# A change to a kernel

A Trainium2 kernel in raw Bass. Each change is traced through the code before it is run; then its result is given, and at the end why.

## The inputs

The reference program's inputs, by name, type and shape:

~~~text
L0_attn_x: float32 [1, 1024, 256]
L0_attn_wq: float32 [256, 256]
L0_attn_wk: float32 [256, 256]
L0_attn_wv: float32 [256, 256]
L0_attn_wo: float32 [256, 256]
L0_ffn_gate_weight: float32 [64, 256]
L0_ffn_w_gate: float32 [64, 256, 96]
L0_ffn_w_up: float32 [64, 256, 96]
L0_ffn_w_down: float32 [64, 96, 256]
~~~

## The kernel

This version passes the check below. Parts that the changes do not touch are left out, as marked.

~~~python
from contextlib import ExitStack
import concourse.bass as bass
from concourse import mybir
F32 = mybir.dt.float32
F32R = mybir.dt.float32r
BF16 = mybir.dt.bfloat16
I32 = mybir.dt.int32
U32 = mybir.dt.uint32
ALU = mybir.AluOpType
ACT = mybir.ActivationFunctionType
AX = mybir.AxisListType
P = 128
N = 1024
D = 256
NT = N // P
DC = D // P
H = 16
DK = D // H
HG = 4
# ... lines 20 to 22 left out
E = 64
K = 8
I = 96
W_ROW = DC * 2 * I
EXTRA = 32
# ... lines 28 to 33 stand in the diff
XROWS = N * K + 2 * P
SPILL_UNITS = 2 * P
TURN = 21
SPILL_TURNS = 3
# ... lines 38 to 43 left out
BOUNDED = "the table is made of experts clamped to E - 1"
B_BANKS, PV_BANK, A_BANKS = (0, 1, 2, 3), 4, (5, 6, 7)
RING, GU_BANKS, X_BANK, EXTRA_BANK = (0, 1, 2), (3, 4, 5), 6, 7
SPILL_BANK = GU_BANKS[2]
HALF = N // 2
# ... lines 49 to 56 left out
ROWS = P // 2
# ... lines 58 to 68 left out
def goal(g, step, j):
    at = (g * NS + step) * HG + j + 1
    points = [((a * NS + b) * HG + c, work) for (a, b, c), work in PACE]
    for (t, work), (u, more) in zip(points, points[1:]):
        if at <= u:
            return work + (more - work) * (at - t) // (u - t)
# ... lines 75 to 78 left out
NS = len(STEPS)
# ... lines 80 to 82 left out
def attention_order():
# ... lines 84 to 93 left out
    at, taken = {}, [0]
    def fill(key, share):
        here = at[key] = []
        while stream and (taken[0] < share or stream[0][0] == 0 or key[0] != "experts" and stream[0][1][0][-1] % 2 and stream[0][1][0][0] == "max"):
            work, units = stream.pop(0)
            taken[0] += work
# ... lines 100 to 104 left out
    for g in range(G):
        if g == BEFORE_EXPERTS:
            for m in range(E):
                fill(("experts", m), done + (G * WORK - done) * (m + 2) // E)
# ... lines 109 to 118 left out
    for step, last in enumerate(([], [("endpost", 2), ("endpost", 3)], [("endatt", 2), ("endatt", 3)], [("outp", 1, 2), ("outp", 1, 3)])):
        at[(G, step, 0)] = last
    return at
def ring_order():
    order = [("x", 0, 0), ("x", 0, 1)]
# ... lines 124 to 129 stand in the diff
    ctx = ExitStack()
    with ctx:
        def sb(name, shape, dt=F32):
            return ctx.enter_context(nc.sbuf_tensor(name, shape, dt))
        def sem(name):
            return ctx.enter_context(nc.semaphore(name))
        def dram(name, shape, dt=F32):
            return nc.dram_tensor(name, shape, dt).ap()
        WIN = 3 * D + E
# ... lines 139 to 145 left out
        w_out_sb = sb("w_out_sb", [P, DC, D])
        ident = sb("ident", [P, P])
# ... lines 148 to 152 left out
        mask_at = {at: sb(f"mask_at{at + ROWS}", [P, P], BF16) for at in (-ROWS, 0, ROWS)}
# ... lines 154 to 157 left out
        part = sb("part", [P, 1])
# ... lines 159 to 173 left out
        routing = sb("routing", [P, 3, NT * E])
        logits, slot_map, weight_map = (routing[:, a, :].rearrange("p (t e) -> p t e", e=E) for a in range(3))
        top_v = sb("top_v", [P, NT, K])
        chosen = sb("chosen", [P, NT, E], BF16)
# ... lines 178 to 181 left out
        expert_at = sb("expert_at", [P, E])
# ... lines 183 to 199 left out
        n_i = sb("n_i", [P, 2, E], I32)
        n_e = sb("n_e", [P, E])
        vectors = sb("vectors", [P, 4, E])
# ... lines 203 to 210 left out
        picked = scratch[:, 5 * SPILL_UNITS:6 * SPILL_UNITS].rearrange("p (v e) -> p v e", e=E)
# ... lines 212 to 217 left out
        def front_sb(name, shape, dt=F32):
            return front.enter_context(nc.sbuf_tensor(name, shape, dt))
        cos_sb = front_sb("cos_sb", [P, NT, DK])
        sin_sb = front_sb("sin_sb", [P, NT, DK])
        w_in_sb = front_sb("w_in_sb", [P, DC, WIN])
        xnT = front_sb("xnT", [P, DC, N])
# ... lines 224 to 229 left out
        g_first = sb("gate_up_first", [P, EG * W_ROW])
        at = [EG * W_ROW, EG * D, (EG + 1) * XR]
        wgu = [g_first[:, :], probs_flat[:, 0:at[0]]]
        wdn = [rows_sb[0][:, 0:EG * D], probs_flat[:, at[0]:at[0] + at[1]]]
        xe = [rows_sb[1][:, 0:(EG + 1) * XR], probs_flat[:, at[0] + at[1]:sum(at)]]
        xe = [b.rearrange("p (e d) -> p e d", d=XR) for b in xe]
        key_at, key_hi, key_lo, key_rest = (att_flat[:, a * NT * E:(a + 1) * NT * E].rearrange("p (t e) -> p t e", e=E)
                                            for a in range(4))
        def slot_of(g, take):
            return [take(f"{kind}{g}", [P, 2, 2, HALF], F32R) for kind in ("qz", "kz")]
# ... lines 240 to 244 left out
        work = sb("work", [P, 2 * 2 * HG * HALF])
        xT_size, y_size = EG * DC * CAP, EG * D
        xT = [work[:, b * xT_size:(b + 1) * xT_size].rearrange("p (e c n) -> p e c n", e=EG, c=DC) for b in range(2)]
        y_at = 2 * xT_size
        y_sb = [work[:, y_at + b * y_size:y_at + (b + 1) * y_size] for b in range(2)]
# ... lines 250 to 259 stand in the diff
        part_hi = third.enter_context(nc.sbuf_tensor("part_hi", [P, 2, 4, LUMP], F32R))
        part_lo = third.enter_context(nc.sbuf_tensor("part_lo", [P, 2, 4, LUMP], F32R))
        third.close()
        slot3 = slot_of(3, sb)
        qz = [slot0[0], slot1[0], slot2[0], slot3[0]]
        kz = [slot0[1], slot1[1], slot2[1], slot3[1]]
        ps = ctx.enter_context(nc.psum_tensor("ps", [P, 8, 512], F32))
# ... lines 267 to 325 left out
        s_wg = [sem(f"gate_up_loaded{b}") for b in range(2)]
# ... lines 327 to 329 left out
        s_Xx = sem("spare_transposed")
        s_Xe = [sem(f"pair_xT_ready{p}") for p in range(2)]
        s_Xxe = sem("spare_xT_ready")
        s_gu = sem("pair_gate_up")
# ... lines 334 to 339 stand in the diff
        s_yxe = sem("spare_result")
        s_ysc = [sem(f"results_scattered{b}") for b in range(2)]
        s_sX = sem("spill_transposed")
        s_sXe = sem("spill_xT_ready")
# ... lines 344 to 359 left out
        a_at = attention_order()
        a_order = [unit for units in a_at.values() for unit in units]
        a_no = {unit: n for n, unit in enumerate(a_order)}
        places = list(a_at)
        a_before = sum(len(a_at[key]) for key in places[:places.index(("experts", 0))])
        a_after = a_before + sum(len(a_at[("experts", m)]) for m in range(E))
        neg_order = [unit[1:] for unit in a_order if unit[0] == "neg"]
        negs_before = sum(unit[0] == "neg" for unit in a_order[:a_before])
        negs_of = [[unit[1:] for m in range(n * EG, (n + 1) * EG) for unit in a_at[("experts", m)] if unit[0] == "neg"]
                   for n in range(NG)]
# ... lines 370 to 372 left out
        def a_bank(unit):
            return ps[:, bank_of[a_no[unit]], :]
# ... lines 375 to 378 left out
        def head_tile(slots, g, j, tile_no):
            c, t = divmod(tile_no, CT)
# ... lines 381 to 384 left out
        def ring_bank(kind, n, p):
            return ps[:, RING[ring_no[(kind, n, p)] % len(RING)], :]
        def wait_ring(eng, kind, n, p):
            turn = ring_no[(kind, n, p)] - len(RING)
            if turn >= 0:
# ... lines 390 to 396 stand in the diff
                    with eng.Fori(0, TURN) as u:
                        body(turn * TURN + u + (1 - TURN))
        def load_more(eng):
            return eng.value_load(steps_i[0:1, 0:1], min_val=0, max_val=SPILL_TURNS)
        block = ctx.enter_context(nc.Block())
        @block.sync
        def _(sp):
# ... lines 404 to 416 left out
            def stage(g, c):
                n = slice(c * HALF, (c + 1) * HALF)
                f = g * HG * DK
                k_parts, q_parts = (qk_parts[at:at + HG * DK, :, n] for at in (D + f, f))
# ... lines 421 to 440 left out
            def load_gate_up(n):
                sp.dma_start(wgu[n % 2], w_gu[n].rearrange("p e w -> p (e w)")).then_inc(s_wg[n % 2], 16)
            def load_down(n):
                sp.dma_start(wdn[n % 2][0:I, :], w_down[n].rearrange("i e d -> i (e d)")).then_inc(s_wd[n % 2], 16)
# ... lines 445 to 449 left out
            def load_rows(n):
                b = n % 2
                at = registers(first_i[0:1, n * EG:(n + 1) * EG], N * K)
                for e in range(EG):
                    sp.dma_start(xe[b][:, e, :], xd[bass.ds(at[e], P), :]).then_inc(s_xm[b], 16)
                for e in range(EG):
                    sp.dma_start(xe[b][e * EXTRA:(e + 1) * EXTRA, EG, :],
                                 xd[bass.ds(at[e] + P, EXTRA), :]).then_inc(s_xx[b], 16)
# ... lines 458 to 480 left out
            def load_spill(s):
                v = registers(table_gi[0:1, bass.ds(s * EG, EG), :], N * K)
                for e in range(EG):
                    n, i = (nc.s_assert_within(v[3 * e + a], 0, top, skip_runtime_bounds_check_because=BOUNDED)
                            for a, top in ((0, NG - 1), (1, EG - 1)))
                    sp.dma_start(wgu[0][:, e * W_ROW:(e + 1) * W_ROW],
                                 w_gu[bass.ds(n, 1), :, bass.ds(i, 1), :].rearrange("a p b w -> (a p) (b w)"),
                                 ).then_inc(s_spill, 16)
                    sp.dma_start(wdn[0][0:I, e * D:(e + 1) * D],
                                 w_down[bass.ds(n, 1), :, bass.ds(i, 1), :].rearrange("a p b w -> (a p) (b w)"),
                                 ).then_inc(s_spill, 16)
# ... lines 492 to 498 stand in the diff
                    sp.wait_ge(s_X, 2)
                    sp.wait_ge(s_Xx, 1)
                    sp.wait_ge(s_dst, 2)
                    load_rows(2)
                if n + 1 < NG:
# ... lines 504 to 506 left out
                if n + 3 < NG:
                    load_rows(n + 3)
                sp.wait_ge(s_dn, 2 * n + 2)
                sp.wait_ge(s_dnx, n + 1)
                if n + 2 < NG:
                    load_down(n + 2)
                if n == NG - 2:
# ... lines 514 to 523 left out
            for b in range(2):
                sp.wait_ge(s_ysc[b], 16 * (EG + 1) * NG // 2)
# ... lines 526 to 533 left out
        def _(pool):
# ... lines 535 to 540 left out
            link(pool.memset(ident[:, :], 0.0))
            pool.affine_select(out=ident[:, :], in_=ident[:, :], compare_op=ALU.not_equal, fill=1.0, base=0,
# ... lines 543 to 545 left out
            for n, (lo, hi) in enumerate(zip(LN_BATCHES, LN_BATCHES[1:])):
# ... lines 547 to 551 left out
            def constants(n):
# ... lines 553 to 567 left out
                if n == 1:
                    pool.memset(ones_r[:, :].bitcast(F32), 1.0).then_inc(s_const, 1)
                    for at in (-ROWS, ROWS):
                        link(pool.memset(one_at[at][:, :], 0.0))
                        pool.affine_select(out=one_at[at][:, :], in_=one_at[at][:, :], compare_op=ALU.not_equal, fill=1.0,
                                           base=-at, pattern=[[-1, P]], channel_multiplier=1).then_inc(s_const, 1)
# ... lines 574 to 592 left out
            for t in range(NT):
# ... lines 594 to 596 left out
                pool.tensor_tensor(qk_rot[:, t % 2, :], rope_c[:, t % 2, :], rope_s[:, t % 2, :],
                                   ALU.add).then_inc(s_rot, 1)
# ... lines 599 to 602 left out
            pool.tensor_tensor(key_at, chosen[:, :, :], by_expert_at, ALU.mult).then_inc(s_key, 1)
            pool.wait_ge(s_e, 1)
            pool.tensor_tensor(weight_map[:, :, :], weight_map[:, :, :], chosen[:, :, :], ALU.mult).then_inc(s_key, 1)
            pool.wait_ge(s_key, 2)
            pool.tensor_tensor(key_hi, key_at, weight_map[:, :, :], ALU.add).then_inc(s_key, 1)
# ... lines 608 to 650 left out
        def _(act):
# ... lines 652 to 656 left out
            def xT_out(t):
                act.wait_ge(s_xT, t + 1)
                act.activation(xnT[:, :, t * P:(t + 1) * P],
                               ps[:, t % 2, 0:DC * P].rearrange("p (c n) -> p c n", n=P), ACT.Copy).then_inc(s_xTe, 1)
            def v_out(t):
                act.wait_ge(s_projv, t + 1)
                bank = ps[:, 4 + t % 2, :]
                act.activation(logits[:, t, :], bank[:, D:D + E], ACT.Copy)
                act.activation(v_aug[:, t, :, 0:DK], bank[:, 0:D].rearrange("p (h c) -> p h c", c=DK),
                               ACT.Copy).then_inc(s_vlog, 1)
            def hi_out(t):
# ... lines 668 to 671 left out
                act.activation(part_hi[:, m % 2, :, t % 2 * P:(t % 2 + 1) * P],
                               ps[:, 6 + t % 2, :].rearrange("p (b n) -> p b n", n=P), ACT.Copy).then_inc(s_hi, 1)
            xT_out(0)
            for t in range(NT):
# ... lines 676 to 680 left out
                act.activation(rows_twin[:, t, 0:D], rows[:, t, 0:D], ACT.Copy).then_inc(s_twin, 1)
# ... lines 682 to 684 left out
            def exps(g, step, j):
# ... lines 686 to 692 left out
                act.activation(probs[:, turn % 4, j, here], ps[:, B_BANKS[n % len(B_BANKS)], here],
                               ACT.Exp, scale=DK ** -0.5).then_inc(s_be, 1)
            def att_out(g, c):
                act.wait_ge(s_pv, g * NS + (CT if c == 0 else NS))
                if g >= 1:
                    act.wait_ge(s_ap, a_no[("post", g - 1, c)] + 1)
# ... lines 699 to 709 stand in the diff
            def result(n, p):
                b = n % 2
                act.wait_ge(s_dn, n * 2 + p + 1)
                if p == 0:
# ... lines 714 to 717 left out
                for e in range(2):
                    i = 2 * p + e
                    last = act.activation(y_sb[b][:, i * D:(i + 1) * D], bank[:, e * D:(e + 1) * D], ACT.Copy,
                                          scale=w_slot[:, n % 4, i:i + 1])
                last.then_inc(s_ye, 1)
            def spare_result(n):
                act.wait_ge(s_dnx, n + 1)
                act.activation(yx_sb[n % 2], ps[:, EXTRA_BANK, D:2 * D], ACT.Copy,
                               scale=w_slot[:, n % 4, EG:EG + 1]).then_inc(s_yxe, 1)
            def spill_group(s):
                act.wait_ge(s_sgu, s + 1)
                act.activation(spill_th, ps[0:I, SPILL_BANK, 0:2 * EG * EXTRA].rearrange("p (e w n) -> p e w n", e=EG, w=2)
                               [:, :, 0, :], ACT.Tanh, scale=0.5).then_inc(s_sth, 1)
# ... lines 731 to 735 left out
                if isinstance(s, int):
                    act.wait_ge(s_ysc[0], 16 * (EG + 1) * NG // 2)
                else:
                    act.wait_ge(s_ssc, s * 16)
                act.activation(yx_sb[0], ps[:, EXTRA_BANK, D:2 * D], ACT.Copy,
                               scale=w_slot[:, 0, EG:EG + 1]).then_inc(s_sye, 1)
# ... lines 742 to 752 stand in the diff
                more = load_more(act)
                spill_group(0)
                loop_groups(act, more, spill_group)
            for g in range(G):
                if g == BEFORE_EXPERTS:
                    att_out(g - 1, 1)
                    experts()
# ... lines 760 to 769 left out
            for m in range(2):
                here = slice(m * 2 * P, (m + 1) * 2 * P)
                act.activation(att_raw[:, HALF + m * 2 * P:HALF + (m + 1) * 2 * P], ps[:, PV_BANK, here],
                               ACT.Copy).then_inc(s_acc, 1)
        @block.tensor
        def _(pe):
            def x_transpose(t):
# ... lines 777 to 779 left out
                for c in range(DC):
                    last = pe.transpose(ps[:, t % 2, c * P:(c + 1) * P], rows[:, t, c * P:(c + 1) * P], ident[:, :])
                last.then_inc(s_xT, 1)
            def project(t):
# ... lines 784 to 786 left out
                for c in range(DC):
                    last = pe.matmul(ps[:, 2 + t % 2, 0:2 * D], xnT[:, c, t * P:(t + 1) * P],
                                     w_in_sb[:, c, 0:2 * D], start=(c == 0), stop=(c == DC - 1))
                last.then_inc(s_proj, 1)
            def project_v(t):
                if t >= 2:
                    pe.wait_ge(s_vlog, t - 1)
                for c in range(DC):
                    last = pe.matmul(ps[:, 4 + t % 2, 0:WIN - 2 * D], xnT[:, c, t * P:(t + 1) * P],
                                     w_in_sb[:, c, 2 * D:WIN], start=(c == 0), stop=(c == DC - 1))
                last.then_inc(s_projv, 1)
            def qk_transpose(t):
# ... lines 799 to 801 left out
                for b in range(4):
                    last = pe.transpose(ps[:, 6 + t % 2, b * P:(b + 1) * P], qk_rot[:, t % 2, b * P:(b + 1) * P],
                                        ident[:, :])
# ... lines 805 to 836 left out
            def max_scores(g, i, u):
# ... lines 838 to 847 left out
                for a in range(len(heads)):
                    for w, bank in units:
                        j = a_units(i)[w][0][a]
                        last = pe.matmul(bank[:, a * width:(a + 1) * width], head_tile(qz, g, j, i),
                                         kz[g][head_rows(j), lo // HALF, j // 2, 0:width], start=(a == 0), stop=True,
                                         skip_group_check=True)
                        if not diagonal:
                            last.then_inc(s_ap, 1)
                if diagonal:
                    for part in range(2):
                        for w, bank in units:
                            row = a_units(i)[w][0][0] % 2
                            r = slice(row * ROWS, (row + 1) * ROWS)
                            at = (row - part) * ROWS
# ... lines 862 to 869 left out
            def neg_transpose(g, c):
# ... lines 871 to 875 left out
                pe.transpose(bank[0:HG * CT, 0:P], mx[:, g % 2, c, :, :].rearrange("p h i -> p (h i)"),
                             ident[:, :]).then_inc(s_ap, 1)
            def scores(g, step, pair):
# ... lines 879 to 894 left out
                if diagonal:
                    for part in range(2):
                        for h, j in enumerate(heads):
                            at = (h - part) * ROWS
                            width = (part + 1) * ROWS
                            last = pe.matmul(bank[h][:, a:a + width], one_at[at][head_rows(j), :],
                                             mask_at[at][head_rows(j), 0:width], start=False, stop=True,
                                             skip_group_check=True)
                            if part:
                                last.then_inc(s_bp, 1)
            def pv(g, step):
# ... lines 906 to 912 left out
                for j in range(HG):
                    last = pe.matmul(ps[VW * j:VW * j + VC, PV_BANK, here], v_aug[:, kt, g * HG + j, :],
                                     probs[:, (g * NS + step) % 4, j, here], start=False, stop=True,
                                     skip_group_check=True)
                last.then_inc(s_pv, 1)
            def post(g, q):
                bank = a_free(("post", g, q))
                pe.wait_ge(s_acc, 2 * g + q + 1)
                for t in range(4):
                    last = pe.transpose(bank[:, t * P:(t + 1) * P], att_raw[:, (4 * q + t) * P:(4 * q + t + 1) * P],
                                        ident[:, :])
                last.then_inc(s_ap, 1)
            def end_post(m):
                bank = a_free(("endpost", m))
                pe.wait_ge(s_acc, 2 * G - 2 + m)
                for t in range(2):
                    last = pe.transpose(bank[:, t * P:(t + 1) * P], att_raw[:, (2 * m + t) * P:(2 * m + t + 1) * P],
                                        ident[:, :])
                last.then_inc(s_ap, 1)
            def end_transposes(m):
                bank = a_free(("endatt", m))
                pe.wait_ge(s_att, 2 * G - 2 + m)
                for t in range(2):
                    last = pe.transpose(bank[:, t * P:(t + 1) * P], att[:, 2 * m + t, P:2 * P], ident[:, :])
# ... lines 937 to 943 left out
            def att_transposes(h, q):
                bank = a_free(("attq", h, q))
                pe.wait_ge(s_att, 2 * (2 * h + 1) + q + 1)
                for t in range(CT):
                    last = pe.transpose(bank[:, t * P:(t + 1) * P], att[:, q * CT + t, h * P:(h + 1) * P], ident[:, :])
# ... lines 949 to 956 left out
            def transpose_pair(n, p):
                if p == 0:
                    pe.wait_ge(s_xm[n % 2], 16 * EG * (n // 2 + 1))
                wait_ring(pe, "x", n, p)
                bank = ring_bank("x", n, p)
                for e in range(2):
                    for c in range(DC):
                        last = pe.transpose(bank[:, (2 * e + c) * P:(2 * e + c + 1) * P],
                                            xe[n % 2][:, 2 * p + e, c * P:(c + 1) * P], ident[:, :])
                last.then_inc(s_X, 1)
            def transpose_spare(n):
                pe.wait_ge(s_xx[n % 2], 16 * EG * (n // 2 + 1))
                if n >= 2:
                    pe.wait_ge(s_yxe, n - 1)
                for c in range(DC):
                    last = pe.transpose(ps[:, EXTRA_BANK, c * P:(c + 1) * P],
# ... lines 973 to 1013 stand in the diff
                for c in range(DC):
                    last = pe.transpose(ps[:, EXTRA_BANK, c * P:(c + 1) * P], xe[0][:, EG, c * P:(c + 1) * P], ident[:, :])
                last.then_inc(s_sX, 1)
                pe.wait_ge(s_sXe, s + 1)
                for e in range(EG):
                    for w in range(2):
                        at_bank = (2 * e + w) * EXTRA
                        for c in range(DC):
                            at = e * W_ROW + (2 * c + w) * I
                            last = pe.matmul(ps[0:I, SPILL_BANK, at_bank:at_bank + EXTRA], wgu[0][:, at:at + I],
                                             xT[0][:, e, c, P:CAP], start=(c == 0), stop=(c == DC - 1),
                                             skip_group_check=True)
                last.then_inc(s_sgu, 1)
                if isinstance(s, int):
                    pe.wait_ge(s_ye, 2 * NG)
# ... lines 1029 to 1032 left out
                for e in range(EG):
                    last = pe.matmul(ps[EXTRA * e:EXTRA * (e + 1), EXTRA_BANK, D:2 * D], spill_h[:, e, :],
                                     wdn[0][0:I, e * D:(e + 1) * D], start=True, stop=True, skip_group_check=True)
                last.then_inc(s_sdn, 1)
            def experts():
                pe.wait_ge(s_ad, a_before)
                transpose_pair(0, 0)
                transpose_pair(0, 1)
# ... lines 1041 to 1059 stand in the diff
                loop_groups(pe, more, spill_group)
                pe.wait_ge(s_sye, more * TURN + 1)
            make = {"max": max_scores, "neg": neg_transpose, "post": post, "table": spread_columns,
                    "attq": att_transposes, "outp": out_pair, "endpost": end_post, "endatt": end_transposes}
            pv_turns = [(g, step) for g in range(G) for step in range(NS)]
            for g, step, j in (key for key in places if key[0] != "experts"):
                if (g, step, j) == (BEFORE_EXPERTS, 0, 0):
                    pv(g - 1, NS - 1)
                    experts()
# ... lines 1069 to 1077 left out
                for kind, *what in a_at[(g, step, j)]:
                    make[kind](*what)
# ... lines 1080 to 1082 left out
        def _(dve):
# ... lines 1084 to 1088 left out
            def measure(t):
# ... lines 1090 to 1092 left out
                dve.tensor_scalar(var_eps[:, t:t + 1], moments[:, t, 1:2], EPS, None, ALU.add).then_inc(s_var, 1)
            def normalise(t):
                dve.wait_ge(s_rstd, sum(t >= border for border in LN_BATCHES))
                dve.tensor_scalar(rows[:, t, 0:D], x_sb[:, t, :], moments[:, t, 0:1], rstd[:, t:t + 1],
                                  ALU.subtract, ALU.mult).then_inc(s_xn, 1)
            def rotate(t):
# ... lines 1099 to 1102 left out
                qk = ps[:, 2 + t % 2, :].rearrange("p (h c) -> p h c", c=DK)
                def table(tab):
                    return tab[:, t, :].rearrange("p (a c) -> p a c", a=1).to_broadcast([P, heads, DK])
                dve.tensor_tensor(rope_c[:, t % 2, :].rearrange("p (h c) -> p h c", c=DK), qk, table(cos_sb),
                                  ALU.mult).then_inc(s_rope, 1)
                for odd in range(2):
                    dve.tensor_tensor(rope_s[:, t % 2, :].rearrange("p (h c) -> p h c", c=DK)[:, :, odd::2],
                                      qk[:, :, 1 - odd::2], table(sin_sb)[:, :, odd::2], ALU.mult).then_inc(s_rope, 1)
# ... lines 1111 to 1151 left out
            def count():
# ... lines 1153 to 1160 left out
            def find_slots():
                link(dve.tensor_tensor(slot_map[:, :, :], slot_map[:, :, :], chosen[:, :, :], ALU.mult))
                for t in range(NT):
                    dve.max(slot_f[:, t, :], slot_map[:, t, :]).then_inc(s_slotf, 1)
                    if t >= 1:
                        dve.wait_ge(s_slotf, t)
                        dve.tensor_scalar(slot_i[:, t - 1, :], slot_f[:, t - 1, :], -1.0, None, ALU.add).then_inc(s_sloti, 1)
                dve.wait_ge(s_slotf, NT)
                dve.tensor_scalar(slot_i[:, NT - 1, :], slot_f[:, NT - 1, :], -1.0, None, ALU.add).then_inc(s_sloti, 1)
            count()
            def weights():
# ... lines 1172 to 1187 left out
                dve.scalar_tensor_tensor(meta[:, :, :, 1], hi_f[:, :, :], 0.5,
                                         top_r[:, :].rearrange("p (t a) -> p t a", a=1).to_broadcast([P, NT, K]),
                                         ALU.mult, ALU.mult).then_inc(s_w, 1)
            def drops():
# ... lines 1192 to 1194 left out
                dve.tensor_scalar(first_i[0:1, :], first_row[0:1, :], -1.0, None, ALU.add).then_inc(s_first, 1)
                dve.tensor_scalar(drop[:, :, 0:EG], cnt[:, :].rearrange("p (n e) -> p n e", e=EG), part[:, 0:1], BIG,
                                  ALU.is_le, ALU.mult).then_inc(s_drop, 1)
                for e in range(EG):
                    q = slice(e * EXTRA, (e + 1) * EXTRA)
                    dve.tensor_scalar(drop[q, :, EG], cnt[q, e::EG], lane[q, 1:2], BIG,
                                      ALU.is_le, ALU.mult).then_inc(s_drop, 1)
# ... lines 1202 to 1226 left out
            def tables(q):
# ... lines 1228 to 1230 left out
                if q == 0:
# ... lines 1232 to 1235 left out
                    dve.tensor_tensor(table_gi[0:1, :, 2], bank[0:1, n:2 * n], unit_at[0:1, :], ALU.add).then_inc(s_table, 1)
# ... lines 1237 to 1257 left out
            def use_neg(g, c):
# ... lines 1259 to 1261 left out
                link(dve.tensor_scalar(neg_hi[:, g % 2, c, :], bank, -1.0, None, ALU.mult))
                dve.scalar_tensor_tensor(neg_lo[:, g % 2, c, :], bank, -1.0, neg_hi[:, g % 2, c, :].bitcast(F32),
                                         ALU.mult, ALU.subtract).then_inc(s_neg, 1)
                dve.wait_ge(s_neg, neg_order.index((g, c)) + 1)
                dve.sem_inc(s_ad, 1)
            def use_post(g, q):
# ... lines 1268 to 1271 left out
                dve.tensor_tensor(
# ... lines 1273 to 1275 left out
                    ALU.mult).then_inc(s_att, 1)
                dve.wait_ge(s_att, 2 * g + q + 1)
                dve.sem_inc(s_ad, 1)
            def use_end_post(m):
# ... lines 1280 to 1284 left out
                dve.tensor_tensor(
                    att[:, 2 * m:2 * m + 2, (G - 1) * HG * DK:G * HG * DK].rearrange("p t (h c) -> p t h c", c=DK),
                    bank[:, :, :, 0:DK], share.to_broadcast([P, 2, HG, DK]), ALU.mult).then_inc(s_att, 1)
# ... lines 1288 to 1299 left out
            def use_outp(h, m):
                unit = ("outp", h, m)
                dve.wait_ge(s_ap, a_no[unit] + 1)
                two = x_sb[:, 2 * m:2 * m + 2, :].rearrange("p t d -> p (t d)")
                dve.tensor_tensor(two, a_bank(unit), two, ALU.add).then_inc(s_res, 1)
                residuals[0] += 1
                dve.wait_ge(s_res, residuals[0])
# ... lines 1307 to 1330 stand in the diff
                if n == 0:
                    dve.wait_ge(s_drop, EG + 1)
                dve.wait_ge(s_xm[n % 2], 16 * EG * (n // 2 + 1))
                dve.wait_ge(s_xx[n % 2], 16 * EG * (n // 2 + 1))
                if n >= 4:
                    dve.wait_ge(s_ysc[n % 2], 16 * (EG + 1) * (n // 2 - 1))
                dve.tensor_tensor(dst[:, n % 4, :], xe[n % 2][:, :, ID], drop[:, n, :], ALU.add).then_inc(s_dst, 1)
                dve.tensor_copy(w_slot[:, n % 4, :], xe[n % 2][:, :, WEIGHT]).then_inc(s_dst, 1)
            def spill_group(s):
                dve.wait_ge(s_sX, s + 1)
                dve.tensor_copy(xT[0][:, :, :, P:CAP].rearrange("p e c n -> p c e n"),
                                ps[:, EXTRA_BANK, 0:D].rearrange("p (c e n) -> p c e n", c=DC, e=EG)).then_inc(s_sXe, 1)
                if isinstance(s, int):
                    dve.wait_ge(s_spill, SPILL_LOADS)
                    dve.wait_ge(s_ysc[0], 16 * (EG + 1) * NG // 2)
# ... lines 1346 to 1348 left out
                dve.tensor_tensor(dst[:, 0, EG:EG + 1], xe[0][:, EG, ID:ID + 1], drop_now[:, :], ALU.add).then_inc(s_sdst, 1)
                dve.tensor_copy(w_slot[:, 0, EG:EG + 1], xe[0][:, EG, WEIGHT:WEIGHT + 1]).then_inc(s_sdst, 1)
                dve.wait_ge(s_sth, s + 1)
                bank = ps[0:I, SPILL_BANK, 0:2 * EG * EXTRA].rearrange("p (e w n) -> p e w n", e=EG, w=2)
                if isinstance(s, int):
                    dve.wait_ge(s_dnx, NG)
                dve.scalar_tensor_tensor(spill_sg, spill_th, 1.0, bank[:, :, 0, :], ALU.add, ALU.mult).then_inc(s_ssg, 1)
                dve.wait_ge(s_ssg, s + 1)
                dve.tensor_tensor(spill_h, spill_sg, bank[:, :, 1, :], ALU.mult).then_inc(s_sh, 1)
            def experts():
                address(0)
# ... lines 1360 to 1373 stand in the diff
                loop_groups(dve, more, spill_group)
            def combine(t):
                dve.wait_ge(s_g[t % GBUFS], 16 * (t // GBUFS + 1))
                ranks = gathered[t % GBUFS]
                for half in (K // 2, K // 4):
                    link(dve.tensor_tensor(ranks[:, 0:half, :], ranks[:, 0:half, :], ranks[:, half:2 * half, :], ALU.add))
                dve.tensor_tensor(y_sum, ranks[:, 0, :], ranks[:, 1, :], ALU.add).then_inc(s_sum, 1)
                dve.wait_ge(s_sum, t + 1)
                dve.tensor_tensor(x_sb[:, t, :], x_sb[:, t, :], y_sum, ALU.add).then_inc(s_comb, 1)
# ... lines 1383 to 1385 left out
            use = {"attq": use_attq, "outp": use_outp, "endpost": use_end_post, "endatt": use_end_att, "table": tables, "max": use_max, "neg": use_neg, "post": use_post}
            for g, step, j in (key for key in places if key[0] != "experts"):
                if (g, step, j) == (BEFORE_EXPERTS, 0, 0):
                    experts()
# ... lines 1390 to 1392 left out
                for kind, *what in a_at[(g, step, j)]:
                    use[kind](*what)
# ... lines 1395 to 1398 left out
def kernel(**inputs):
# ... lines 1400 to 1412 left out
    gu = gu.reshape(NG, EG, DC, P, 2 * I).transpose(0, 3, 1, 2, 4).reshape(NG, P, EG, DC * 2 * I)
    down = a["L0_ffn_w_down"].reshape(NG, EG, I, D).transpose(0, 2, 1, 3)
# ... lines 1415 to 1420 left out
    args = [nc.dram_tensor(k, v.shape, mybir.dt.from_np(v.dtype), kind="ExternalInput").ap() for k, v in arrays.items()]
    out = nc.dram_tensor("out", (N, D), F32, kind="ExternalOutput").ap()
# ... lines 1423 to 1425 left out
~~~

## The check

Each version is built for the chip and then run in the instruction-level simulator with its race detector on. The run must end, and the outputs must be finite and agree with the reference within bounds. A version can fail by a data race, a semaphore race, a deadlock, NaN or inf, wrong values, a read of memory that it has not written, or a refusal by the build. The simulator fills memory that was never written with NaN and refuses most reads of bytes that still belong to an earlier tile.

## Change 1, to the kernel above

~~~diff
--- before.py
+++ after.py
@@ -28,6 +28,7 @@
 EXTRA_BITS = 5
 CAP = P + EXTRA
 EG = 4
+UNITS = 3
 NG = E // EG
 XR = 272
 ID, WEIGHT = D, D + 1
@@ -124,6 +125,7 @@
     for n in range(NG):
         for p in range(2):
             order += [("x", n + 1, p)] if n + 1 < NG else []
+        for p in range(2):
             order += [("y", n, p)]
     return order
 def build(nc, x, cos, sin, w_in, w_out, w_gu, w_down, out):
@@ -250,10 +252,13 @@
         yx_at = y_at + 2 * y_size
         yx_sb = [work[:, yx_at + b * D:yx_at + (b + 1) * D] for b in range(2)]
         h_at = yx_at + 2 * D
-        def hidden_part(n):
-            return work[0:I, h_at + n * CAP:h_at + (n + 1) * CAP]
-        th, sg, hh = [hidden_part(n) for n in (0, 1, 2)], [hidden_part(n) for n in (3, 4)], [hidden_part(5 + n) for n in range(EG)]
-        spill_th, spill_sg, spill_h = (work[0:I, h_at + (9 + a) * CAP:h_at + (9 + a) * CAP + EG * EXTRA]
+        hidden_at = [h_at + a for a in (0, 2 * I, 4 * I)]
+        th, sg, hs = ([work[:, at + a * (EG + 1) * I:at + a * (EG + 1) * I + size] for at, size in zip(hidden_at, (2 * I, 2 * I, I))]
+                      for a in range(3))
+        hT_at = h_at + 3 * (EG + 1) * I
+        hT = work[0:I, hT_at:hT_at + (EG + 1) * P].rearrange("p (e n) -> p e n", n=P)
+        spill_at = hT_at + (EG + 1) * P
+        spill_th, spill_sg, spill_h = (work[0:I, spill_at + a * P:spill_at + (a + 1) * P]
                                        .rearrange("p (e n) -> p e n", e=EG) for a in range(3))
         gathered = [work[:, b * K * D:(b + 1) * K * D].rearrange("p (k d) -> p k d", d=D) for b in range(GBUFS)]
         third = ExitStack()
@@ -334,6 +339,8 @@
         s_th = sem("pair_tanh")
         s_sg = sem("pair_silu")
         s_h = sem("pair_hidden")
+        s_hT = sem("hidden_transposed")
+        s_hTe = sem("hidden_columns_ready")
         s_dn = sem("pair_down")
         s_dnx = sem("spare_down")
         s_ye = sem("pair_result")
@@ -390,7 +397,21 @@
                 was, m, q = ring[turn]
                 eng.wait_ge(s_Xe[q], m + 1) if was == "x" else eng.wait_ge(s_ye, 2 * m + q + 1)
         def gate_up_bank(m):
-            return ps[0:I, GU_BANKS[m % len(GU_BANKS)], :]
+            n, k = divmod(m, UNITS)
+            return ps[:, GU_BANKS[k], 0:(2 * I if k == UNITS - 1 else 4 * I)]
+        def halves(k, both):
+            if k == UNITS - 1:
+                return both[:, 0:I], both[:, I:2 * I]
+            parts = both.rearrange("p (e w n) -> p e w n", e=2, w=2)
+            return parts[:, :, 0, :], parts[:, :, 1, :]
+        def unit_view(k, part):
+            return part if k == UNITS - 1 else part.rearrange("p (e n) -> p e n", e=2)
+        def hidden_columns(k):
+            if k == 0:
+                return ps[0:I, GU_BANKS[0]:GU_BANKS[1] + 1, 4 * I:4 * I + P]
+            if k == 1:
+                return ps[0:I, GU_BANKS[2], 2 * I:2 * I + 2 * P].rearrange("p (e n) -> p e n", n=P)
+            return ps[0:I, EXTRA_BANK:EXTRA_BANK + 1, 0:P]
         def loop_groups(eng, more, body):
             with eng.Fori(1, SPILL_TURNS + 1) as turn:
                 with eng.If(turn <= more):
@@ -492,7 +513,7 @@
                     sp.dma_start(xe[0][e * EXTRA:(e + 1) * EXTRA, EG, :],
                                  xd[bass.ds(v[3 * e + 2], EXTRA), :]).then_inc(s_spill, 16)
             for n in range(NG):
-                sp.wait_ge(s_gu, EG * (n + 1))
+                sp.wait_ge(s_gu, UNITS * (n + 1))
                 if n + 2 < NG:
                     load_gate_up(n + 2)
                 if n == 0:
@@ -699,11 +720,16 @@
                 act.activation(att_raw[:, c * HALF:(c + 1) * HALF], ps[:, PV_BANK, :], ACT.Copy).then_inc(s_acc, 1)
             def tanh(m):
                 act.wait_ge(s_gu, m + 1)
-                act.activation(th[m % 3], gate_up_bank(m)[:, 0:CAP], ACT.Tanh, scale=0.5).then_inc(s_th, 1)
+                k = m % UNITS
+                act.activation(unit_view(k, th[k]), halves(k, gate_up_bank(m))[0], ACT.Tanh, scale=0.5).then_inc(s_th, 1)
+            def hidden_out(n, k):
+                act.wait_ge(s_hT, n * UNITS + k + 1)
+                e, count = ((0, 2), (2, 2), (EG, 1))[k]
+                act.activation(hT[:, e:e + count, :], hidden_columns(k), ACT.Copy).then_inc(s_hTe, 1)
             def xT_pair(n):
                 act.wait_ge(s_X, n * 2 + 1)
                 if n >= 2:
-                    act.wait_ge(s_gu, EG * (n - 1))
+                    act.wait_ge(s_gu, UNITS * (n - 1))
                 act.activation(xT[n % 2][:, 0:2, :, 0:P],
                                ring_bank("x", n, 0).rearrange("p (e c n) -> p e c n", e=2, c=DC),
                                ACT.Copy).then_inc(s_Xe[0], 1)
@@ -742,11 +768,14 @@
             def experts():
                 xT_pair(0)
                 for n in range(NG):
-                    for e in range(EG):
-                        tanh(n * EG + e)
+                    for k in range(UNITS):
+                        tanh(n * UNITS + k)
                     if n + 1 < NG:
                         xT_pair(n + 1)
+                    hidden_out(n, 0)
+                    hidden_out(n, 1)
                     result(n, 0)
+                    hidden_out(n, 2)
                     result(n, 1)
                     spare_result(n)
                 act.wait_ge(s_table, 2)
@@ -973,41 +1002,55 @@
                                         xe[n % 2][:, EG, c * P:(c + 1) * P], ident[:, :])
                 last.then_inc(s_Xx, 1)
             def gate_up(m):
-                n, e = divmod(m, EG)
+                n, k = divmod(m, UNITS)
                 b = n % 2
-                if e in (0, 2):
-                    pe.wait_ge(s_Xe[e // 2], n + 1)
-                if e == 0:
+                if k == 0:
+                    pe.wait_ge(s_Xe[0], n + 1)
+                    pe.wait_ge(s_wg[b], 16 * (n // 2 + 1))
+                if k == 1:
+                    pe.wait_ge(s_Xe[1], n + 1)
+                if k == 2:
                     pe.wait_ge(s_Xxe, n + 1)
-                    pe.wait_ge(s_wg[b], 16 * (n // 2 + 1))
-                if m >= len(GU_BANKS):
-                    pe.wait_ge(s_h, m - len(GU_BANKS) + 1)
+                if n >= 1:
+                    pe.wait_ge(s_h, m - UNITS + 1)
                 bank = gate_up_bank(m)
-                for w in range(2):
-                    for c in range(DC):
-                        at = e * W_ROW + (2 * c + w) * I
-                        last = pe.matmul(bank[:, w * CAP:(w + 1) * CAP], wgu[b][:, at:at + I], xT[b][:, e, c, :],
-                                         start=(c == 0), stop=(c == DC - 1))
+                for c in range(DC):
+                    for e in range(EG) if k == UNITS - 1 else (2 * k, 2 * k + 1):
+                        at = e * W_ROW + 2 * c * I
+                        weights_of = wgu[b][:, at:at + 2 * I]
+                        if k == UNITS - 1:
+                            last = pe.matmul(bank[e * EXTRA:(e + 1) * EXTRA, :], xT[b][:, e, c, P:CAP], weights_of,
+                                             start=(c == 0), stop=(c == DC - 1), skip_group_check=True)
+                        else:
+                            last = pe.matmul(bank[:, e % 2 * 2 * I:(e % 2 + 1) * 2 * I], xT[b][:, e, c, 0:P], weights_of,
+                                             start=(c == 0), stop=(c == DC - 1), skip_group_check=True)
                 last.then_inc(s_gu, 1)
+            def hidden_transposes(n, k):
+                pe.wait_ge(s_h, n * UNITS + k + 1)
+                if k == UNITS - 1:
+                    pe.wait_ge(s_Xxe, min(n + 2, NG))
+                for e in range(1 if k == UNITS - 1 else 2):
+                    last = pe.transpose(hidden_columns(k)[:, e, :], hs[k][:, e * I:(e + 1) * I], ident[:, :])
+                last.then_inc(s_hT, 1)
             def down(n, p):
-                pe.wait_ge(s_h, n * EG + 2 * p + 2)
+                pe.wait_ge(s_hTe, n * UNITS + p + 1)
                 wait_ring(pe, "y", n, p)
                 bank = ring_bank("y", n, p)
                 for e in range(2):
-                    last = pe.matmul(bank[:, e * D:(e + 1) * D], hh[2 * p + e][:, 0:P],
+                    last = pe.matmul(bank[:, e * D:(e + 1) * D], hT[:, 2 * p + e, :],
                                      wdn[n % 2][0:I, (2 * p + e) * D:(2 * p + e + 1) * D], start=True, stop=True)
                 last.then_inc(s_dn, 1)
             def spare_down(n):
-                pe.wait_ge(s_Xxe, min(n + 2, NG))
+                pe.wait_ge(s_hTe, (n + 1) * UNITS)
                 for e in range(EG):
-                    last = pe.matmul(ps[EXTRA * e:EXTRA * (e + 1), EXTRA_BANK, D:2 * D], hh[e][:, P:CAP],
+                    last = pe.matmul(ps[EXTRA * e:EXTRA * (e + 1), EXTRA_BANK, D:2 * D], hT[:, EG, e * EXTRA:(e + 1) * EXTRA],
                                      wdn[n % 2][0:I, e * D:(e + 1) * D], start=True, stop=True, skip_group_check=True)
                 last.then_inc(s_dnx, 1)
             def spill_group(s):
                 if isinstance(s, int):
                     pe.wait_ge(s_spill, SPILL_LOADS)
                     pe.wait_ge(s_yxe, NG)
-                    pe.wait_ge(s_h, E)
+                    pe.wait_ge(s_h, UNITS * NG)
                 else:
                     pe.wait_ge(s_spill, s * (SPILL_LOADS + 16) + SPILL_LOADS)
                     pe.wait_ge(s_sye, s)
@@ -1041,19 +1084,27 @@
                 transpose_spare(0)
                 pe.wait_ge(s_acc, 2 * BEFORE_EXPERTS)
                 for n in range(NG):
-                    for m in range(n * EG, (n + 1) * EG):
-                        gate_up(m)
-                        for kind, *what in a_at[("experts", m)]:
-                            make[kind](*what)
+                    for k in range(UNITS):
+                        gate_up(n * UNITS + k)
+                        if k < 2:
+                            for kind, *what in a_at[("experts", n * EG + k)]:
+                                make[kind](*what)
                     if n + 1 < NG:
                         transpose_pair(n + 1, 0)
                         transpose_spare(n + 1)
+                    hidden_transposes(n, 0)
+                    if n + 1 < NG:
+                        transpose_pair(n + 1, 1)
+                    hidden_transposes(n, 1)
                     pe.wait_ge(s_wd[n % 2], 16 * (n // 2 + 1))
                     down(n, 0)
-                    if n + 1 < NG:
-                        transpose_pair(n + 1, 1)
+                    hidden_transposes(n, 2)
+                    for kind, *what in a_at[("experts", n * EG + 2)]:
+                        make[kind](*what)
                     down(n, 1)
                     spare_down(n)
+                    for kind, *what in a_at[("experts", n * EG + 3)]:
+                        make[kind](*what)
                 pe.wait_ge(s_table, 2)
                 more = load_more(pe)
                 spill_group(0)
@@ -1307,24 +1358,24 @@
                 dve.sem_inc(s_ad, 1)
             residuals = [0]
             def hidden(m):
+                n, k = divmod(m, UNITS)
                 dve.wait_ge(s_th, m + 1)
-                if m >= EG:
-                    dve.wait_ge(s_dn, 2 * (m // EG - 1) + m % EG // 2 + 1)
-                    dve.wait_ge(s_dnx, m // EG)
-                bank = gate_up_bank(m)
-                dve.scalar_tensor_tensor(sg[m % 2], th[m % 3], 1.0, bank[:, 0:CAP], ALU.add, ALU.mult).then_inc(s_sg, 1)
+                gate, up = halves(k, gate_up_bank(m))
+                dve.scalar_tensor_tensor(unit_view(k, sg[k]), unit_view(k, th[k]), 1.0, gate, ALU.add, ALU.mult).then_inc(s_sg, 1)
                 dve.wait_ge(s_sg, m + 1)
-                dve.tensor_tensor(hh[m % EG], sg[m % 2], bank[:, CAP:2 * CAP], ALU.mult).then_inc(s_h, 1)
+                if n >= 1:
+                    dve.wait_ge(s_hT, m - UNITS + 1)
+                dve.tensor_tensor(unit_view(k, hs[k]), unit_view(k, sg[k]), up, ALU.mult).then_inc(s_h, 1)
             def xT_pair(n):
                 dve.wait_ge(s_X, n * 2 + 2)
                 if n >= 2:
-                    dve.wait_ge(s_gu, EG * (n - 1))
+                    dve.wait_ge(s_gu, UNITS * (n - 1))
                 dve.tensor_copy(xT[n % 2][:, 2:4, :, 0:P], ring_bank("x", n, 1)
                                 .rearrange("p (e c n) -> p e c n", e=2, c=DC)).then_inc(s_Xe[1], 1)
             def xT_spare(n):
                 dve.wait_ge(s_Xx, n + 1)
                 if n >= 2:
-                    dve.wait_ge(s_gu, EG * (n - 1))
+                    dve.wait_ge(s_gu, UNITS * (n - 1))
                 dve.tensor_copy(xT[n % 2][:, :, :, P:CAP].rearrange("p e c n -> p c e n"),
                                 ps[:, EXTRA_BANK, 0:D].rearrange("p (c e n) -> p c e n", c=DC, e=EG)).then_inc(s_Xxe, 1)
             def address(n):
@@ -1360,14 +1411,19 @@
                 xT_pair(0)
                 xT_spare(0)
                 for n in range(NG):
-                    for m in range(n * EG, (n + 1) * EG):
-                        hidden(m)
-                        for kind, *what in a_at[("experts", m)]:
+                    for k in range(2):
+                        hidden(n * UNITS + k)
+                        for kind, *what in a_at[("experts", n * EG + k)]:
                             use[kind](*what)
                     if n + 1 < NG:
+                        xT_spare(n + 1)
+                    hidden(n * UNITS + 2)
+                    if n + 1 < NG:
                         address(n + 1)
-                        xT_spare(n + 1)
                         xT_pair(n + 1)
+                    for k in (2, 3):
+                        for kind, *what in a_at[("experts", n * EG + k)]:
+                            use[kind](*what)
                 dve.wait_ge(s_table, 2)
                 more = load_more(dve)
                 spill_group(0)
~~~

### Trace

1. Hunks in order.
 - `UNITS = 3`.
 - `ring_order`: per n, both x(n+1) turns come first, then both y(n) turns.
 - `work` layout: th, sg, hs become 128-partition tiles; hT is new and the spill tiles move.
 - New semaphores `s_hT` and `s_hTe`.
 - `gate_up_bank`, `halves`, `unit_view`, `hidden_columns`: banks 3, 4, 5, and bank 7 for the spare.
 - SP: `s_gu` threshold is UNITS*(n+1).
 - ACT: `tanh`, `hidden_out`, `xT_pair` and the loop.
 - PE: `gate_up`, `hidden_transposes`, `down`, `spare_down`, `spill_group`, the loop.
 - DVE: `hidden`, `xT_pair`, `xT_spare`, the loop.

2. Shapes. I = 96, so 2I = 192 and 4I = 384. Units 0 and 1 put [tokens, 384] in banks 3 and 4. Unit 2 puts [128, 192] in bank 5, 32 rows per expert. xT `[:, e, c, 0:P]` is the stationary operand, giving 128 output partitions. The moving weights at `e * W_ROW + 2*c*I` cover w = 0 and w = 1, matching the old `(2c+w)*I`. The spare output rows start at 0, 32, 64 and 96, which are legal column tiles.

3. Is accumulation safe with c outside e? In unit 0 the order is c0e0 start, c0e1 start, c1e0, c1e1. Both experts write partitions 0-127 of bank 3, in columns 0:192 and 192:384. The Trainium skill's PSUM page states that `first_mm` clears bits over the whole 2 KiB bank on the written quadrants.
 - c0e0 sets bits 0:192.
 - c0e1, with `start=(c == 0)`, clears all bits of the bank, overwrites 192:384 and sets those.
 - c1e0, with start False, finds bits 0:192 clear, so it overwrites and the c = 0 half of expert e0 is lost.
 - c1e1 finds its bits set and adds.
 Thus e0 of each pair keeps only half of the contraction.

4. Does anything close that? `range(EG) if k == UNITS - 1 else (2 * k, 2 * k + 1)` is the inner loop, so both experts' groups are open at once. `skip_group_check=True` disables the group check on this. The earlier code had c inside w, so each group finished before the next start. `max_scores` uses `start=(a == 0)`, consistent with this whole-bank clearing. For unit 2 the four experts lie in different quadrants, and groups in different quadrants are independent, so those sums are right.

5. Magnitude. For experts 4n and 4n+2, gate and up come from the second 128 of 256 input features. That changes th, sg and hs at order one for half of the experts' main rows. The values stay finite. No line recomputes them.

6. Earlier failures: data hazards on banks 3-5. `hidden_columns(0)` writes columns 384:512 of banks 3 and 4 after s_h reaches 3n+1. Bank 4 is also read by DVE for unit 1. Question: can the transpose into bank 4 meet DVE's `hidden(3n+1)`? `hidden_transposes(n, 0)` waits only for `n*UNITS + 0 + 1`. Between that and gate_up(3n+1), PE also issues gate_up(3n+2), attention units, `transpose_pair(n+1, 0)` and `transpose_spare(n+1)`. `transpose_pair(n+1,0)` uses `wait_ring`, whose turn is three back.

7. Ring by hand: x00 0, x01 1, x10 2, x11 3, y00 4, y01 5, x20 6, x21 7, y10 8, y11 9. x(n+1,0) at turn 4n+2 waits for turn 4n-1; for n = 1 turn 6 waits turn 3, x11, hence `s_Xe[1]` ≥ 2. That copy is issued by DVE in iteration 0, so it gives no order after hidden(4). `transpose_spare(2)` waits s_yxe ≥ 1, from iteration 0 too. So the printed waits leave the transpose into bank 4 unordered against tanh(3n+1) on ACT and hidden(3n+1) on DVE; both may still be reading columns 0:384 of bank 4.

8. Does that collide? The PSUM page says a TensorE write with a reader on one bank and quadrant raises an error even at disjoint columns. The attention units in `a_at[("experts", n*EG+1)]` precede on PE, and `a_free` may wait on earlier consumers, but its lines are left out. DVE order: hidden(3n), its attention uses, hidden(3n+1). PE after hidden(3n) signals needs only its own issue done. The attention tile made after gate_up(3n) is consumed by DVE between hidden(3n) and hidden(3n+1), so nothing printed forces hidden(3n+1) before the transpose. The same unit also writes bank 3, whose readers ended with s_h 3n+1. Bank 5: `hidden_transposes(n,1)` writes columns 192:448 after s_h ≥ 3n+2, while hidden(3n+2) reads columns 0:192 of bank 5 on DVE. Between them PE's `transpose_pair(n+1,1)` waits turn 4n, y(n-1,0), which is no closer. DVE runs `xT_spare(n+1)` and then hidden(3n+2), so the transpose may be ready exactly while hidden(3n+2) reads bank 5.

9. Is this conflict certain on the schedule? For bank 5: s_h ≥ 3n+2 arrives; DVE next does `xT_spare`, which waits s_Xx, already signalled by PE before hidden_transposes(n,0). DVE then does about 256 columns before hidden(3n+2), while PE does transpose_pair and two transposes. Also ACT's tanh(3n+2) reads bank 5 once s_gu ≥ 3n+3, possibly long before. The two accesses have no semaphore chain: PE's wait of s_h = 3n+2 is behind DVE's later reads. A checker that orders by semaphores, and treats bank sharing between engines as a conflict, would report it; one that compares bytes only would see columns 192:448 against 0:192, disjoint.

10. Other byte hazards. hT reuse: `hidden_out(n,0)` overwrites hT[0:2], read by down(n-1,0); ACT passed `result(n-1,0)`, which waits s_dn, so closed. For e = 4, `spare_result(n-1)` waited s_dnx. hs rewrite waits s_hT at the same unit. sg rewrite follows on DVE itself; its prior reader's s_h is waited by no DVE line, but both are in-order vector operations of one engine, with write after read. th[k] rewritten by tanh(m+3): s_gu m+4 needs PE's s_h ≥ m+1, closed. Bank rewrites by gate_up(3(n+1)+k) must follow ACT's hidden_out of iteration n: down(n,*) waited s_hTe 3n+2 and spare_down 3n+3, closed.

11. Spare bank 7: `hidden_columns(2)` writes columns 0:128 after s_Xxe ≥ n+2, closing the xT read; `transpose_spare(n+2)` waits s_yxe ≥ n+1, later than hidden_out(n,2). spare_down writes D:2D after s_hTe. `EXTRA_BANK` is 7, closed.

12. Deadlock trip n = 0. PE: units, pair(1,0), spare(1), then hidden_transposes needs hidden(0), which needs only tanh. pair(1,1) at turn 3 waits turn 0, s_Xe[0] ≥ 1. ACT xT_pair(1) follows tanh 0-2 and needs s_X 3, already issued. DVE xT_spare needs s_Xx 2. y00 turn 4 waits turn 1; y01 turn 5 waits x10, s_Xe[0] 2, from ACT before hidden_out. Last n: spare wait min(NG+1, NG). No cycle.

13. Ranking. The lost partial sum in steps 3-5 holds on every schedule. The bank-sharing in steps 6-9 touches disjoint bytes and depends on how the two accesses are ordered and whether bank granularity is tracked; if it is flagged it comes first. The certain fault is numeric: half of the experts' hidden rows lack one half of the contraction, with finite outputs. The forecast is wrong values, with a race on banks 4 and 5 as the second candidate.

Verdict before the run: it gives wrong values (chance of passing: 4 in 100).

### Result

The version failed with a data race.

~~~text
PsumBankConflict: PSUM bank conflict (core 0): PE WRITE(ps) and the earlier Activation READ(ps) both use PSUM bank 4, partitions 0-31, and nothing orders them: the earlier instruction is Activation instruction #197 and engine PE is only synchronized with Activation instructions through #196.
Prior Instruction I-2709 : ACT Activation wait:S[pair_gate_up]>=2 out=[dt.float32@work_set+5312:[[8192, 128], [1, 192]]] in=[dt.float32@ps_set+2048:[[4096, 128], [192, 2], [1, 96]], 0, 0.5, 0] func=ActivationFunctionType.Tanh  update:S[pair_tanh]++1
Current Instruction I-4847 :  PE Matmult out=[dt.float32@ps_set+2432:[[4096, 96], [1, 128]]] in=[dt.float32@ident_set:[[128, 128], [1, 128]], dt.float32@work_set+6176:[[8192, 128], [1, 96]]] start_tensor_calc=True stop_tensor_calc=True is_transpose=True tile_size=(128, 128) tile_position=(0, 0)  update:S[hidden_transposed]++1
~~~

## Trying a fix

Step 7 found this: PE's I-4847 (`hidden_transposed`) meets ACT's I-2709, the tanh after `pair_gate_up` >= 2, in bank 4, ordered only through #196. Waiting for the next unit's `s_h` orders banks 4 and 5. Steps 3-4 require completing each expert's accumulation before another start.

~~~diff
--- before.py
+++ after.py
@@ -1015,6 +1015,6 @@
                     pe.wait_ge(s_h, m - UNITS + 1)
                 bank = gate_up_bank(m)
-                for c in range(DC):
-                    for e in range(EG) if k == UNITS - 1 else (2 * k, 2 * k + 1):
+                for e in range(EG) if k == UNITS - 1 else (2 * k, 2 * k + 1):
+                    for c in range(DC):
                         at = e * W_ROW + 2 * c * I
                         weights_of = wgu[b][:, at:at + 2 * I]
@@ -1027,5 +1027,5 @@
                 last.then_inc(s_gu, 1)
             def hidden_transposes(n, k):
-                pe.wait_ge(s_h, n * UNITS + k + 1)
+                pe.wait_ge(s_h, n * UNITS + min(k + 2, UNITS))
                 if k == UNITS - 1:
                     pe.wait_ge(s_Xxe, min(n + 2, NG))
~~~

The wait covers DVE's reads and, through `s_th`, ACT's tanh reads of banks 4 and 5. The wait for `hidden(3n+2)` cannot close a cycle: `transpose_spare(n+1)` is already issued. The swapped loops keep both halves of each sum. The remaining risk is left-out attention bank choices or loading code that relied on the old ring order; the printed waits and the work layout, ending at 7584 of 8192, hold. Chance of passing: 86 in 100.

The patched version passed the check.

The pass confirms both hunks together; no run tested either alone, and the patched version was not run on a chip. The later `s_h` wait cures the bank conflict by real order. It gives up overlap of the transposes with DVE's next unit, bank 3's included. A wait between the two transposes of `hidden_transposes(n, 0)` would spare bank 3's. Unit 2's loops did not need swapping.

## Why change 1 failed

The deciding rule is on the Trainium skill's PSUM page: two engines must not use one bank × quadrant at once, whichever columns they touch. Before the change `hh` went straight into `down`, so in the expert loop, the attention units' left-out bank choices aside, PE's writes to banks 3 to 5 were those of `gate_up`, and its wait for `s_h` ≥ m - 2 came after the bank's last readers. A later unit's `s_h` also covers ACT, since `hidden` waits for `s_th`.

For the sums the rule is that a start clears the written bits of the whole bank on its quadrants, so an open sum there is overwritten.

By that page a chip could be harmed: an overlap raises `PSUM_COLLISION`, and a colliding read mostly returns wrong data, at disjoint columns too. Whether the two overlap in time there is not run.

The trace in hindsight. Steps 6 to 8 reached the fault: "the printed waits leave the transpose into bank 4 unordered against tanh(3n+1) on ACT". Steps 9 and 13 then lost it. Step 9 left open whether a checker compares bytes or banks, and step 13 ranked the race below the wrong sums. The check names a data race among the ways to fail, and step 8 had cited disjoint columns as no defence. A missing order is also met while the instructions run, before any output is compared.

Step 7 worked n = 1. At n = 0, where the message fired, turn 2 has no ring wait and `transpose_spare(1)` has no `s_yxe` wait, so the gap is plainer.

Step 9 has DVE go from `hidden(3n+1)` straight to `xT_spare`. The loop first runs the attention uses of `a_at[("experts", n * EG + 1)]`, and the last n has no `xT_spare` there. The missing order on bank 5 stands all the same.

Step 10 closed the `sg` reuse on engine order alone. A printed chain is what closes it: `s_h`, `gate_up`, `s_gu`, `tanh`, `s_th`.

The second fault, the lost sums of steps 3 to 5, was never judged in the first run, which failed with the bank conflict instead of a comparison of outputs. The patched version has `e` outside `c`, so it lacks it. Bank 5's pair was not reported either; the same changed wait, `s_h` ≥ n·UNITS + 3 for k = 1, orders it.

To carry over. When a change puts a new TensorE write in spare columns of a PSUM bank, list every other engine's reads and writes of that whole bank × quadrant and find the wait that orders each; disjoint columns close nothing. Rank such a missing order above a numeric fault, since it is met before outputs are compared.
